# A change to a kernel

A Trainium2 kernel in Tile. Each change is traced through the code before it is run; then its result is given, and at the end why.

## The inputs

From the reference program:

~~~python
kernel_name = 'mk_gnn_ffn_d1_gnn_r16_c94e8f'
~~~

The reference program's inputs, by name, type and shape:

~~~text
x: float32 [3125, 768]
src: int32 [50000]
dst: int32 [50000]
L0_gnn_W1: float32 [768, 768]
L0_gnn_a_src1: float32 [8, 96]
L0_gnn_a_dst1: float32 [8, 96]
L0_gnn_b1: float32 [768]
L0_gnn_W2: float32 [768, 768]
L0_gnn_a_src2: float32 [1, 768]
L0_gnn_a_dst2: float32 [1, 768]
L0_gnn_b2: float32 [768]
L0_ffn_router_w: float32 [8, 768]
L0_ffn_probe_w: float32 [24, 768]
L0_ffn_router_emb: float32 [8, 24]
L0_ffn_fatigue: float32 [8]
L0_ffn_energy: float32 [8]
L0_ffn_w_fast1: float32 [8, 768, 192]
L0_ffn_w_slow1: float32 [8, 768, 192]
L0_ffn_h_fast1: float32 [8, 768, 192]
L0_ffn_m_gate1: float32 [8]
L0_ffn_b1: float32 [8, 192]
L0_ffn_w_fast2: float32 [8, 192, 768]
L0_ffn_w_slow2: float32 [8, 192, 768]
L0_ffn_h_fast2: float32 [8, 192, 768]
L0_ffn_m_gate2: float32 [8]
L0_ffn_b2: float32 [8, 768]
~~~

## The kernel

This version passes the check below. Parts that the changes do not touch are left out, as marked.

~~~python
import math
from contextlib import ExitStack
import numpy as np
import concourse.bass as bass
import concourse.tile as tile
from concourse import mybir
F32 = mybir.dt.float32
F16 = mybir.dt.float16
BF = mybir.dt.bfloat16
I32 = mybir.dt.int32
AF = mybir.ActivationFunctionType
OP = mybir.AluOpType
AX = mybir.AxisListType
PSUM = bass.MemoryType.PSUM
DRAM = bass.MemoryType.DRAM
N = 3125
C = 768
E = 50000
NT = 25
NP = NT * 128
NB = 49
ET = 9
EC = 391
EP = 51456
LO = [0, 0, 8, 16, 24, 32, 40, 40, 40]
WIN = 24
RW = 16 + 2 * C
GW = RW + 32
H1 = 8
# ... lines 30 to 37 stand in the diff
def constants():
    p = np.arange(128)
    c16 = np.zeros((128, 128 + 64 + ET * WIN + 128 + 128 + MT), np.float16)
    c16[:, :128] = np.eye(128)
    c16[:, 128:192] = np.arange(64)
    o = 192 + ET * WIN
    c16[:, 192:o] = (np.array(LO)[:, None] + np.arange(WIN)).reshape(-1)
    c16[:, o:o + 128] = p[:, None] < p[None, :]
    c16[:, o + 128:o + 256] = p
    c16[:, o + 256:] = np.arange(MT)
    c32 = np.zeros((128, 128 + 126 + 126 + 8 + 2 + MT + NT), np.float32)
    c32[:, :128] = np.eye(128)
    j = np.arange(126)
    c32[:, 128:254] = 64 * (j // ET)
    c32[:, 254:380] = np.array(LO)[j % ET]
    c32[:, 380:388] = np.arange(8)
    c32[:, 388] = 128 - p
    c32[:, 389] = p < N - 128 * (NT - 1)
    c32[:, 390:390 + MT] = np.arange(MT)
    c32[:, 390 + MT:] = 31 - np.arange(NT)
    return {"c16": c16, "c32": c32}
class K:
    pass
def build(tc, a, upto=99):
    nc = tc.nc
    V, A, T, G, SY = nc.vector, nc.scalar, nc.tensor, nc.gpsimd, nc.sync
    es = ExitStack()
    with es:
        per = es.enter_context(tc.tile_pool(name="per", bufs=1))
        dram = es.enter_context(tc.tile_pool(name="dram", bufs=1, space=DRAM))
        pstack = es.enter_context(ExitStack())
        gnn = pstack.enter_context(tc.tile_pool(name="gnn", bufs=1, side="right"))
        def dtile(name, shape, dt):
            if name in a:
                return a[name]
            return dram.tile(shape, dt, name=name)
        tab1 = dtile("tab1", [NP, RW // 2], I32)
        tab2 = dtile("tab2", [NP, RW // 2], I32)
        c16 = per.tile([128, 448 + ET * WIN + MT], F16)
        SY.dma_start(c16, a["c16"])
        c32 = per.tile([128, 390 + MT + NT], F32)
        SY.dma_start(c32, a["c32"])
        idh = c16[:, 0:128]
        iota64 = c16[:, 128:192]
        iwin = c16[:, 192:192 + ET * WIN].rearrange("p (t d) -> p t d", t=ET)
        o = 192 + ET * WIN
        tril = c16[:, o:o + 128]
        iota128 = c16[:, o + 128:o + 256]
        iota56h = c16[:, o + 256:]
        idf = c32[:, 0:128]
        iota8 = c32[:, 380:388]
        iota56 = c32[:, 390:390 + MT]
        NFL = 256
        flg = per.tile([128, 2, NFL], F32)
        V.memset(flg, 0.0)
        nflag = [0, 0]
        def flag(kind=0):
            nflag[kind] += 1
            return flg[:, kind, nflag[kind] - 1:nflag[kind]]
        idx = gnn.tile([128, NB * ET], I32)
        drel = gnn.tile([128, NB * ET], F16)
        alall = gnn.tile([128, NT, 16], F32)
        aldm = gnn.tile([128, NB, 2, 2, 16], F16)
        V.memset(aldm, 0.0)
        ones = per.tile([128, 128], F16)
        V.memset(ones, 1.0)
        w2h = gnn.tile([128, 6, C], F16)
        w2l = gnn.tile([128, 6, C], F16)
        v2 = gnn.tile([96, 8, 4], F16)
        rwh = gnn.tile([128, 6, 2, RR], F16)
        w1d = dram.tile([8, 128, W1W], F16, name="w1d")
        w2d = dram.tile([8, 97, W2W], F16, name="w2d")
        tab3 = dtile("tab3", [NP, C], I32)
        rt = per.tile([128, NT, RR], F32)
        rf = per.tile([128, 6, RR], F32)
        b1c = gnn.tile([96, H1], F32)
        SY.dma_start(b1c, a["b1"].rearrange("(h p) -> p h", h=H1))
        lnb = gnn.tile([128, 1], F32)
        V.memset(lnb, 14 * math.log(2.0))
        def rsqrt(out, var, t, scale, eps=1e-5):
# ... lines 118 to 211 left out
        with ExitStack() as p1:
# ... lines 213 to 263 left out
            def prep_w1(k):
# ... lines 265 to 267 left out
                for j in range(2):
                    tm = sb.tile([128, C], F32, name="tm")
                    (V, G)[j].tensor_tensor(tm, w1r[k], avec[:, j], op=OP.mult)
# ... lines 271 to 281 left out
            cnt = one.tile([128, NB + 1], F32)
            cnth = one.tile([128, NB + 1], F16)
            cjunk = one.tile([128, EC], F16)
            stf = one.tile([128, NB + 1], F32)
            sti = one.tile([128, NB + 1], I32)
# ... lines 287 to 291 left out
            def starts():
                V.tensor_copy(cnth, cnt)
                ps = pp.tile([128, NB + 1], F32, name="misc")
# ... lines 295 to 297 left out
                d = one.tile([128, NB], F32)
                V.tensor_tensor(d, stf[:, 1:], stf[:, :NB], op=OP.subtract)
# ... lines 300 to 353 left out
            def moe1(e):
# ... lines 355 to 357 left out
                G.tensor_tensor(r[0], r[0], r[2], op=OP.add)
# ... lines 359 to 363 left out
                SY.dma_start(w1d[e][:, 0:W1W - 192], o.rearrange("p k l c -> p (k l c)"))
            def moe2(e):
# ... lines 366 to 370 left out
                G.tensor_tensor(r[0][0:96], r[0][0:96], r[2][0:96], op=OP.add)
# ... lines 372 to 376 left out
                SY.dma_start(w2d[e], o.rearrange("p k l c -> p (k l c)"))
            def moe_bias():
# ... lines 379 to 385 left out
                G.memset(br, 0.0)
# ... lines 387 to 389 left out
                SY.dma_start(w1d.rearrange("e p c -> p e c")[:, :, W1W - 192:], br)
# ... lines 391 to 443 left out
            for i in range(NT):
# ... lines 445 to 453 left out
                if i < 7:
                    counts(7 * i, min(7 * i + 7, NB))
                if i == 7:
                    counts(NB, NB + 1)
# ... lines 458 to 462 left out
                if 10 <= i < 20:
                    for b in range(5 * (i - 10), min(NB, 5 * (i - 9))):
# ... lines 465 to 511 left out
        for j in range(3):
            g = big[:, j * ET * GW:(j + 1) * ET * GW].rearrange("p (t c) -> p t c", t=ET)
            G.memset(g[:, :, RW:], 0.0)
            GB.append(g)
        w2s = big[0:97, 0:8 * W2W].rearrange("p (e c) -> p e c", e=8)
        w1s = big[:, 8 * W2W:].rearrange("p (e c) -> p e c", e=8)
# ... lines 518 to 521 left out
        for j in range(2):
            r = mid.tile([128, 3, 2, H1], BF, name=f"rd{j}")
            V.memset(r, 0.0)
            RD.append(r)
        later = [[] for _ in range(5)]
        def layer(lp, pp, tab, H, aldm, smm, epi, bg=None, last=None):
# ... lines 528 to 531 left out
            def gather(b, t):
                G.indirect_dma_start(out=GB[b % 3][:, t, 0:RW].bitcast(I32), out_offset=None, in_=tab,
                                     in_offset=bass.IndirectOffsetOnAxis(ap=idx[:, ET * b + t:ET * b + t + 1], axis=0))
            def oh(b):
                OH[b] = lp.tile([128, ET + 1, 64], F16, name="oh", bufs=4)
                V.tensor_tensor(OH[b][:, :ET], iota64[:, None, :].to_broadcast([128, ET, 64]),
                                drel[:, ET * b:ET * b + ET, None].to_broadcast([128, ET, 64]), op=OP.is_equal)
                V.memset(OH[b][:, ET], 0.0)
            def tr(b):
                pt = pp.tile([128, 5, 128], F16, name="pt")
                for j in range(5):
                    T.transpose(pt[:, j, :], OH[b][:, 2 * j:2 * j + 2, :], idh)
                OT[b] = lp.tile([128, 5, 128], F16, name="oT", bufs=3)
                A.activation(OT[b], pt, AF.Copy)
            def ex(b):
                EE[b] = pp.tile([128, 512], F32, name="erz", bufs=2)
                e = EE[b][:, 0:10 * NCH].rearrange("p (j q n) -> p j (q n)", j=5, q=2)
                for j in range(5):
                    for hl in range(2):
                        T.matmul(e[:, j, :], OT[b][:, j, :], aldm[:, b, hl].rearrange("p q n -> p (q n)"),
                                 start=(hl == 0), stop=(hl == 1))
            def wt1(b):
                e = EE[b][:, 0:10 * NCH].rearrange("p (t n) -> p t n", n=NCH)[:, 0:ET]
                g = GB[b % 3][:, :, 0:2 * H].bitcast(F32)
                wk = AL[b] = K()
                u = lp.tile([128, ET, H], F32, name="u")
                V.tensor_tensor(u, e[:, :, 0:H], g, op=OP.add)
                V.scalar_tensor_tensor(u, u, 0.2, u, op0=OP.mult, op1=OP.max)
                V.tensor_tensor(u, u, e[:, :, H:], op=OP.subtract)
                wk.w = lp.tile([128, ET, H], F32, name="w")
                A.activation(wk.w, u, AF.Exp, bias=lnb, scale=2.0 ** -6)
                wk.mk = lp.tile([128, ET, WIN], mybir.dt.int16, name="mk")
                V.tensor_tensor(wk.mk, iwin, drel[:, ET * b:ET * b + ET, None].to_broadcast([128, ET, WIN]),
                                op=OP.is_equal)
                V.tensor_scalar(wk.w, wk.w, 2.0 ** 15, None, op0=OP.min)
                wk.h = lp.tile([128, 2, ET, H], F16, name="wh")
                A.activation(wk.h[:, 0], wk.w, AF.Copy)
                V.tensor_scalar(wk.mk, wk.mk, -1.0, None, op0=OP.mult)
                V.tensor_tensor(wk.h[:, 1], wk.w, wk.h[:, 0], op=OP.subtract)
            def zz(b):
                z = EE[b][:, 400:400 + H]
                wk = AL[b]
                for t in range(ET):
                    for hl in range(2):
                        T.matmul(z, OH[b][:, t:t + 2, :].rearrange("p t d -> p (t d)"), wk.h[:, hl, t, :],
                                 start=(t == 0 and hl == 0), stop=(t == ET - 1 and hl == 1))
            def wt2(b):
                z = EE[b][0:64, 400:400 + H]
                zc = lp.tile([64, H], F32, name="zc")
                V.tensor_scalar(zc, z, 1e-30, None, op0=OP.max)
                V.reciprocal(zc, zc)
                rd = RD[b % 2]
                rb = rd[0:64, :, 0, 0:H]
                V.tensor_copy(rb[:, 0], zc)
                V.tensor_tensor(zc, zc, rb[:, 0], op=OP.subtract)
                V.tensor_copy(rb[:, 1], zc)
                V.tensor_tensor(rb[:, 2], zc, rb[:, 1], op=OP.subtract)
                A.activation(rd[64:128, :, 1, 0:H], rb, AF.Copy)
            def rr(b):
                r = EE[b][:, 320:320 + 10 * H].rearrange("p (j q n) -> p j q n", j=5, q=2)
                for j in range(5):
                    for s in range(3):
                        T.matmul(r[:, j], OT[b][:, j, :], RD[b % 2][:, s, :, 0:H], start=(s == 0), stop=(s == 2))
            def wt3(b):
                r = EE[b][:, 320:320 + 10 * H].rearrange("p (t n) -> p t n", n=H)[:, 0:ET]
                wk = AL[b]
                wk.al = lp.tile([128, ET, H], F32, name="al")
                V.scalar_tensor_tensor(wk.al, wk.w, 2.0 ** 14, r, op0=OP.mult, op1=OP.mult)
                wk.ap = lp.tile([128, ET, 2, H, 2], F16, name="ap")
                A.activation(wk.ap[:, :, 0], wk.al[:, :, :, None].to_broadcast([128, ET, H, 2]), AF.Copy)
            def wt4(b):
                wk = AL[b]
                V.tensor_tensor(wk.ap[:, :, 1], wk.al[:, :, :, None].to_broadcast([128, ET, H, 2]), wk.ap[:, :, 0],
                                op=OP.subtract)
                S[b] = lp.tile([128, ET, 2, H, WIN], F16, name="S")
                V.tensor_tensor(
                    S[b].bitcast(I32).rearrange("p t l h d -> p t (l h) d"),
                    wk.mk.bitcast(I32)[:, :, None, :].to_broadcast([128, ET, 2 * H, WIN // 2]),
                    wk.ap.bitcast(I32).rearrange("p t l h d -> p t (l h) d").to_broadcast([128, ET, 2 * H, WIN // 2]),
                    op=OP.bitwise_and)
            with tc.manual_schedule():
                for b in range(3):
                    for t in range(ET):
                        gather(b, t)
# ... lines 616 to 621 stand in the diff
                    if on(1):
# ... lines 623 to 628 stand in the diff
                        for t in range(0, 4):
                            smm(it, t, S[it])
                            if on(3):
                                gather(it + 3, t)
                    some(2, 1)
                    if on(1):
                        zz(it + 1)
                    if on(3):
                        oh(it + 3)
                    some(0, 1)
                    some(2, 1)
                    if on(1):
                        wt2(it + 1)
                        rr(it + 1)
                    if on(0):
                        for t in range(4, ET):
                            smm(it, t, S[it])
                            if on(3):
                                gather(it + 3, t)
                    some(1, 1)
                    if on(1):
                        wt3(it + 1)
                        wt4(it + 1)
                    some(1, 4)
                    some(3, 3)
                    if on(2):
                        ex(it + 2)
# ... lines 656 to 663 stand in the diff
                    todo = [list(x) for x in later]
                    for x in later:
                        x.clear()
                    def step(n):
                        for f in todo[n]:
                            f()
                        steps[n]()
                    if on(1):
                        wt1(it + 1)
                    step(0)
                    if on(0):
                        for t in range(0, 4):
                            smm(it, t, S[it])
                            if on(3):
                                gather(it + 3, t)
                    if on(1):
                        zz(it + 1)
                    if on(0):
                        for t in range(4, 7):
                            smm(it, t, S[it])
                            if on(3):
                                gather(it + 3, t)
                    if on(3):
                        oh(it + 3)
                    if on(1):
                        wt2(it + 1)
                        rr(it + 1)
                    step(1)
                    if on(1):
                        wt3(it + 1)
                    if on(0):
                        for t in range(7, ET):
                            smm(it, t, S[it])
                            if on(3):
                                gather(it + 3, t)
                    step(2)
                    if on(1):
                        wt4(it + 1)
                    step(3)
                    if on(2):
                        ex(it + 2)
                    if on(3):
                        tr(it + 3)
                    step(4)
        al2 = mid.tile([128, NT, 2], F32)
        with ExitStack() as l1:
            lp = l1.enter_context(tc.tile_pool(name="l1", bufs=2))
            pp = l1.enter_context(tc.tile_pool(name="l1p", bufs=1, space=PSUM))
            Y, VH, VL = {}, {}, {}
            def smm1(b, t, S):
                if t == 0:
                    Y[b] = pp.tile([128, H1, 2, 64], F32, name="Y", bufs=2)
                y, g, lo = Y[b], GB[b % 3], LO[t]
                for h in range(H1):
                    c = 16 + D1 * h
                    T.matmul(y[:, h, :, lo:lo + WIN], g[:, t, c:c + 128], S[:, t, :, h, :],
                             start=(t == 0 and h % 4 == 0), stop=False, skip_group_check=True)
                    T.matmul(y[:, h, 0, lo:lo + WIN], g[:, t, c + C:c + C + 128], S[:, t, 0, h, :],
                             start=False, stop=(t == ET - 1), skip_group_check=True)
            def epi1(b):
                y = Y.pop(b)
                i, par = divmod(b, 2)
                q = K()
                def s0():
                    q.a = lp.tile([96, H1, 64], F32, name="ea")
                    for h in range(H1):
                        A.activation(q.a[:, h], y[0:96, h, 0], AF.Identity, bias=b1c[:, h:h + 1], scale=2.0 ** -20)
                def s1():
                    V.scalar_tensor_tensor(q.a, y[0:96, :, 1], 2.0 ** -20, q.a, op0=OP.mult, op1=OP.add)
                    q.e = lp.tile([96, H1, 64], F32, name="ee")
                    A.activation(q.e, q.a, AF.Exp)
                def s2():
                    V.tensor_scalar(q.a, q.a, 0.0, -1.0, op0=OP.max, op1=OP.add)
                def s3():
                    V.scalar_tensor_tensor(q.a, q.e, 1.0, q.a, op0=OP.min, op1=OP.add)
                    if par == 0:
                        VH[i] = lp.tile([96, H1, 128], F16, name="vh")
                        VL[i] = lp.tile([96, H1, 128], F16, name="vl")
                        if b == NB - 1:
                            V.memset(VH[i], 0.0)
# ... lines 744 to 748 left out
                def s4():
                    if par == 0 and b < NB - 1:
# ... lines 751 to 772 left out
                    later[1].append(lo)
                    later[3].append(fin)
                return [s0, s1, s2, s3, s4]
            layer(lp, pp, tab1, H1, aldm, smm1, epi1)
        def drive(gen, bg):
            def run():
                try:
                    bg[next(gen)].append(run)
# ... lines 781 to 784 left out
        for ph in range(2):
            m = (MA, MT - MA)[ph]
# ... lines 787 to 791 left out
            LS.append(q)
        def lists(one, bank, ph):
            n, m, L = (PA, NT)[ph], (MA, MT - MA)[ph], LS[ph]
# ... lines 795 to 822 left out
            while d < n + 1:
# ... lines 824 to 844 left out
            if ph == 0:
                V.tensor_scalar(rse, ts, -1.0, float(MA), op0=OP.mult, op1=OP.add)
# ... lines 847 to 898 left out
                                slt[:, n0:n0 + w, None].to_broadcast([128, w, m]), op=OP.is_equal)
                V.tensor_tensor(om[:, 0:w], oe[:, 0:w, None, :].to_broadcast([128, w, 4, m]),
                                vx[:, n0:n0 + w, :, None].to_broadcast([128, w, 4, m]), op=OP.mult)
                yield 2
                acc = bank()[:, 0:4 * m]
                for x in range(w):
                    T.matmul(acc, op_[:, x], om[:, x].rearrange("p a b -> p (a b)"), start=(x == 0), stop=(x == w - 1))
                yield 3
                af = ac.rearrange("p a b -> p (a b)")
                if n0 == 0:
                    V.tensor_copy(af, acc)
                else:
                    V.tensor_tensor(af, af, acc, op=OP.add)
            R = NP if ph else 128 * PA
            V.scalar_tensor_tensor(ac[:, 0], ac[:, 0], 128.0, ac[:, 1], op0=OP.mult, op1=OP.add)
            V.tensor_scalar(L.idm, ac[:, 0], -1.0, 4096.0, op0=OP.mult, op1=OP.add)
            V.tensor_scalar(ac[:, 0], ac[:, 0], float(4096 - R + 1), None, op0=OP.max)
            V.tensor_scalar(L.idg, ac[:, 0], -1.0, 4096.0, op0=OP.mult, op1=OP.add)
            V.tensor_tensor(L.gs, ac[:, 2], ac[:, 3], op=OP.add)
            V.tensor_scalar(L.gs, L.gs, 2.0 ** -24, None, op0=OP.mult)
        alm2 = mid.tile([128, NB, 2, 2, 2], F16)
        V.memset(alm2, 0.0)
        with ExitStack() as l2:
            one = l2.enter_context(tc.tile_pool(name="l2c", bufs=1))
            pp = l2.enter_context(tc.tile_pool(name="l2q", bufs=1, space=PSUM))
            mx = one.tile([128, 2], F32)
            M2 = one.tile([128, 2], F32)
            V.tensor_reduce(mx[:, 0:1], al2[:, :, 0], op=OP.max, axis=AX.X)
            V.tensor_reduce(mx[:, 1:2], al2[:, :, 0], op=OP.min, axis=AX.X)
            V.tensor_scalar(mx[:, 1:2], mx[:, 1:2], -1.0, None, op0=OP.mult)
            colmax(one, pp, M2, mx, 2)
            V.tensor_tensor(mx[:, 0:1], M2[:, 0:1], M2[:, 1:2], op=OP.add)
            V.tensor_scalar(flag(1), mx[:, 0:1], 64.0 * 11.0, None, op0=OP.is_gt)
            alm = one.tile([128, NT, 2], F32)
            almh = one.tile([128, 2, NT, 2], F16)
            V.tensor_copy(alm[:, :, 0], al2[:, :, 1])
            V.tensor_scalar(alm[:, :, 1], al2[:, :, 1], M2[:, 0:1], None, op0=OP.add)
            V.scalar_tensor_tensor(alm[:, :, 1], alm[:, :, 1], 0.2, alm[:, :, 1], op0=OP.mult, op1=OP.max)
            V.tensor_copy(almh[:, 0], alm)
            V.scalar_tensor_tensor(almh[:, 1], alm, 1.0, almh[:, 0], op0=OP.mult, op1=OP.subtract, accum_out=flag())
            for hl in range(2):
                for par in range(2):
                    for q in range(2):
                        nb = NT - par
                        (SY, A)[hl].dma_start(alm2[64 * q:64 * q + 64, par::2, hl, q, :],
                                              almh[64 * par:64 * par + 64, hl, 0:nb, :])
        out = a["out"]
        with ExitStack() as l2:
            lp = l2.enter_context(tc.tile_pool(name="l2", bufs=2))
            one = l2.enter_context(tc.tile_pool(name="l2d", bufs=1))
            pp = l2.enter_context(tc.tile_pool(name="l2p", bufs=1, space=PSUM))
            b2b = one.tile([128, C], F32)
            t = a["b2"]
            A.dma_start(b2b, bass.AP(tensor=t.tensor, offset=t.offset, ap=[[0, 128], [1, C]]))
            tn2 = one.tile([128, 3, 5], F32)
            mv2 = one.tile([128, NT, 2], F32)
            rs2 = one.tile([128, NT], F32)
            nm2 = one.tile([128, NT], F32)
            Y, YH, YL, XB = {}, {}, {}, {}
            def smm2(b, t, S):
                if t == 0:
                    Y[b] = pp.tile([128, 6, 64], F32, name="Y", bufs=2)
                y, g, lo = Y[b], GB[b % 3], LO[t]
                for k in range(6):
                    c = 16 + 128 * k
                    for j, (cc, hl) in enumerate(((c, 0), (c, 1), (c + C, 0))):
                        T.matmul(y[:, k, lo:lo + WIN], g[:, t, cc:cc + 128], S[:, t, hl, 0, :],
                                 start=(t == 0 and k == 0 and j == 0), stop=(t == ET - 1 and j == 2),
                                 skip_group_check=True)
            bg = [[], [], [], []]
            LG = 3
            Q = {}
            def pair(i):
                q = Q[i] = K()
                def w2mm(k0):
                    if k0 == 0:
                        q.ps = pp.tile([128, 1024], F32, name="X")
                    for k in range(k0, k0 + 3):
                        for j, (y, w) in enumerate(((YH[i], w2h), (YH[i], w2l), (YL[i], w2h))):
                            for n0, n1 in ((0, 512), (512, C)):
                                T.matmul(q.ps[:, n0:n1], y[:, k, :], w[:, k, n0:n1], start=(k == 0 and j == 0),
                                         stop=(k == 5 and j == 2))
                    if k0 == 3:
                        bg[1].append(x1)
                def x1():
                    q.x = lp.tile([128, C], F32, name="x1", bufs=LG + 2)
                    V.scalar_tensor_tensor(q.x, q.ps[:, 0:C], 2.0 ** -14, XB.pop(i), op0=OP.mult, op1=OP.add)
                    SY.dma_start(out[128 * i:128 * i + 128, :], q.x)
                    bg[1].append(stats)
                def stats():
                    st = lp.tile([128, 2, 6], F32, name="st")
                    V.bn_stats(st[:, 0], q.x[:, 0:384])
                    V.bn_stats(st[:, 1], q.x[:, 384:768])
                    V.bn_aggr(mv2[:, i], st)
                    if (i % LG == LG - 1 and i < 21) or i in (22, 23, 24):
                        g = i // LG * LG if i < 23 else i
                        rsqrt(rs2[:, g:i + 1], mv2[:, g:i + 1, 1], tn2, 16.0)
                        V.scalar_tensor_tensor(nm2[:, g:i + 1], mv2[:, g:i + 1, 0], -1.0, rs2[:, g:i + 1],
                                               op0=OP.mult, op1=OP.mult)
                        for j in range(g, i + 1):
                            bg[1].append(Q[j].ln)
                            bg[1].append(Q[j].lo)
                def ln():
                    q.n = lp.tile([128, C], F32, name="xn")
                    A.activation(q.n, q.x, AF.Identity, scale=rs2[:, i:i + 1], bias=nm2[:, i:i + 1])
                    q.t = lp.tile([128, 2 * C], F16, name="xr", bufs=3)
                    A.activation(q.t[:, 0:C], q.n, AF.Copy)
                def lo():
                    V.tensor_tensor(q.t[:, C:], q.n, q.t[:, 0:C], op=OP.subtract)
                    SY.dma_start(tab3[128 * i:128 * i + 128, :], q.t.bitcast(I32))
                    q.T = lp.tile([128, 12, 128], F16, name="xT")
                    bg[2].append(lambda: tr(0))
                    bg[2].append(lambda: tr(6))
                    bg[2].append(rtr)
                q.ln, q.lo = ln, lo
                def tr(k0):
                    pt = pp.tile([128, 6, 128], F16, name="pt")
                    for k in range(6):
                        T.transpose(pt[:, k, :], q.t[:, 128 * (k0 + k):128 * (k0 + k) + 128], idh)
                    A.activation(q.T[:, k0:k0 + 6], pt, AF.Copy)
                def rtr():
                    r = pp.tile([128, 512], F32, name="rt")
                    for k in range(6):
                        for j, (xl, hl) in enumerate(((0, 0), (0, 1), (6, 0))):
                            T.matmul(r[:, 0:RR], q.T[:, k + xl, :], rwh[:, k, hl], start=(k == 0 and j == 0),
                                     stop=(k == 5 and j == 2))
                    A.activation(rt[:, i], r[:, 0:RR], AF.Copy)
                    if i == PA - 1:
                        bg[3].append(drive(first(), bg))
                bg[0].append(lambda: w2mm(0))
                bg[0].append(lambda: w2mm(3))
            def epi2(b):
                y = Y.pop(b)
                i, par = divmod(b, 2)
                s = slice(64 * par, 64 * par + 64)
                if par == 0:
                    YH[i] = lp.tile([128, 6, 128], F16, name="yh")
                    YL[i] = lp.tile([128, 6, 128], F16, name="yl")
                    XB[i] = lp.tile([128, C], F32, name="xb")
                    SY.dma_start(XB[i], a["x"][128 * i:128 * i + 128, :])
                    if b == NB - 1:
                        V.memset(YH[i], 0.0)
                        V.memset(YL[i], 0.0)
                A.activation(YH[i][:, :, s], y, AF.Copy, scale=2.0 ** -14)
                def lo():
                    V.scalar_tensor_tensor(YL[i][:, :, s], y, 2.0 ** -14, YH[i][:, :, s], op0=OP.mult,
                                           op1=OP.subtract, accum_out=flag())
                    if par == 0:
                        bg[1].append(lambda: V.tensor_tensor(XB[i], XB[i], b2b, op=OP.add))
                    if par == 1 or b == NB - 1:
                        pair(i)
                bg[1].insert(0, lo)
            q3 = one.tile([128, NT, 24], F32)
            tn3 = one.tile([128, 3, NT], F32)
            gn = route_const(mid, tn3, q3)
            def first():
                yield from route_part(one, rt, gn, tn3, q3, roh, rgt, 0, PA)
                yield from lists(one, lambda: pp.tile([128, 512], F32, name="rt"), 0)
# ... lines 1057 to 1065 stand in the diff
        if "d_al2" in a:
            SY.dma_start(a["d_al2"], al2)
            SY.dma_start(a["d_flg2"], flg.rearrange("p a b -> p (a b)"))
        if upto == 2:
            return
        if upto == 3:
            return
        pstack.close()
        with ExitStack() as m:
            one = m.enter_context(tc.tile_pool(name="moc", bufs=1))
            sb = m.enter_context(tc.tile_pool(name="mo", bufs=2))
            pp = m.enter_context(tc.tile_pool(name="mop", bufs=1, space=PSUM))
            on16 = one.tile([128, 128], F16)
            G.memset(on16, 0.0)
            G.memset(on16[0:1], 16.0)
            G.memset(on16[32:33], 16.0)
            HT, S1 = [], []
            for j in range(2):
                h = one.tile([97, 2, 2, 128], F16, name=f"HT{j}")
                G.memset(h, 0.0)
                G.memset(h[96:97, 0, 0], 64.0)
                HT.append(h)
            for j in range(3):
                h = one.tile([128, W1W + 32], F16, name=f"S1{j}")
                G.memset(h[:, W1W:], 0.0)
                S1.append(h)
            yp = pp.tile([128, 2, C], F32, name="yp")
            q3 = one.tile([128, NT, 24], F32)
            tn3 = one.tile([128, 3, NT], F32)
            XG, S2, XT2 = {}, {}, {}
            def lst(t):
                return (LS[0], t, 128 * PA) if t < MA else (LS[1], t - MA, NP)
            def gather(t):
                L, u, R = lst(t)
                XG[t] = sb.tile([128, 2 * C], F16, name="xg", bufs=7)
                G.indirect_dma_start(out=XG[t].bitcast(I32), out_offset=None, in_=tab3[0:R],
                                     in_offset=bass.IndirectOffsetOnAxis(ap=L.idg[:, u:u + 1], axis=0))
            def stage(t):
                L, u, R = lst(t)
                S2[t] = sb.tile([97, W2W], F16, name="s2", bufs=4)
                r = V.value_load(L.ei[0:1, u:u + 1], min_val=0, max_val=7)
                V.tensor_copy(S1[t % 3][:, 0:W1W], w1s[:, bass.ds(r, 1), :].rearrange("p a b -> p (a b)"))
                V.tensor_copy(S2[t], w2s[:, bass.ds(r, 1), :].rearrange("p a b -> p (a b)"))
            def tr(t):
                pt = pp.tile([128, 16, 128], F16, name="pt")
                xg = XG.pop(t)
                for k in range(12):
                    T.transpose(pt[:, k + (2 if k > 5 else 0), :], xg[:, 128 * k:128 * k + 128], idh)
                XT2[t] = sb.tile([128, 12, 128], F16, name="xT")
                A.activation(XT2[t][:, 0:6], pt[:, 0:6], AF.Copy)
                A.activation(XT2[t][:, 6:12], pt[:, 8:14], AF.Copy)
            def mm1(t):
                hp = pp.tile([128, 2, 256], F32, name="hp", bufs=2)
                s1, xT = S1[t % 3], XT2.pop(t)
                for c in range(2):
                    for k in range(6):
                        for j, (hl, xl) in enumerate(((0, 0), (0, 6), (1, 0))):
                            o = (2 * k + hl) * 192 + 96 * c
                            T.matmul(hp[:, c, 0:128], s1[:, o:o + 128], xT[:, k + xl, :], start=(k == 0 and j == 0),
                                     stop=False)
                    o = 12 * 192 + 96 * c
                    T.matmul(hp[:, c, 0:128], s1[:, o:o + 128], on16, start=False, stop=True)
                rl = sb.tile([96, 2, 128], F32, name="rl")
                A.activation(rl, hp[0:96, :, 0:128], AF.Relu, scale=2.0 ** -9)
                hq = sb.tile([96, 2, 128], F32, name="hq")
                V.tensor_tensor(hq, rl, rl, op=OP.mult)
                ht = HT[t % 2]
                A.activation(ht[0:96, 0], hq, AF.Copy)
                V.scalar_tensor_tensor(ht[0:96, 1], hq, 1.0, ht[0:96, 0], op0=OP.mult, op1=OP.subtract,
                                       accum_out=flag()[0:96])
            def mm2(t):
                L, u, R = lst(t)
                y, ht, s2 = yp[:, t % 2], HT[t % 2], S2.pop(t)
                cs = ((0, 512), (512, C)) if t % 2 == 0 else ((0, 256), (256, C))
                for c in range(2):
                    for j, (hl, wl) in enumerate(((0, 0), (0, 1), (1, 0))):
                        for n0, n1 in cs:
                            o = (2 * c + wl) * C
                            T.matmul(y[:, n0:n1], ht[:, hl, c, :], s2[:, o + n0:o + n1], start=(c == 0 and j == 0),
                                     stop=(c == 1 and j == 2))
                ys = sb.tile([128, C], F32, name="ys", bufs=4)
                A.activation(ys, y, AF.Copy, scale=L.gs[:, u:u + 1])
                G.indirect_dma_start(out=out[0:R], out_offset=bass.IndirectOffsetOnAxis(ap=L.idm[:, u:u + 1], axis=0),
                                     in_=ys, in_offset=None, compute_op=OP.add, bounds_check=R - 1, oob_is_err=False)
            def second():
                yield from route_part(one, rt, gn, tn3, q3, roh, rgt, PA, NT)
                yield from lists(one, lambda: pp.tile([128, 512], F32, name="rt"), 1)
            with tc.manual_schedule():
                bg = [[], [], [], []]
                bg[3].append(drive(second(), bg))
                for t in range(-6, MT):
                    on = lambda d: 0 <= t + d < MT
                    def more(n):
                        for _ in range(n):
                            for k in (2, 3):
                                if bg[k]:
                                    bg[k].pop(0)()
                                    break
                    if on(6):
                        if t + 6 == MA:
# ... lines 1166 to 1198 left out
def slow(tc, a, dram, c16, c32, rf, route, rsqrt):
    nc = tc.nc
    V, A, T, G, SY = nc.vector, nc.scalar, nc.tensor, nc.gpsimd, nc.sync
# ... lines 1202 to 1263 left out
    def gat(H, bias, last):
        D = C // H
        with ExitStack() as m:
# ... lines 1267 to 1274 left out
            with tc.For_i(0, NT, 1) as b:
# ... lines 1276 to 1278 left out
                with tc.For_i(0, EC, 1) as t:
# ... lines 1280 to 1288 left out
                    G.indirect_dma_start(out=g, out_offset=None, in_=sh,
                                         in_offset=bass.IndirectOffsetOnAxis(ap=ix[:, 0], axis=0))
                    dd = sb.tile([128, 8], F32, name="dd")
                    G.indirect_dma_start(out=dd, out_offset=None, in_=sd,
# ... lines 1293 to 1468 left out
~~~

## The check

Each version is built for the chip and then run in the instruction-level simulator with its race detector on. The run must end, and the outputs must be finite and agree with the reference within bounds. A version can fail by a data race, a semaphore race, a deadlock, NaN or inf, wrong values, a read of memory that it has not written, or a refusal by the build. The simulator fills memory that was never written with NaN and refuses most reads of bytes that still belong to an earlier tile. Tile gives a tile its slot at its first write; tiles of one tag take their slots in the order in which the code first writes them, while other ready work may be reordered; a deadlock over slots is found when the kernel is built.

## Change 1, to the kernel above

~~~diff
--- before.py
+++ after.py
@@ -30,8 +30,8 @@
 D1 = 96
 CAP = ET * 128
 MT = 56
-PA = 16
-MA = 25
+PA = 15
+MA = -(-(256 * PA - 8 * 127) // 128)
 W1W = 6 * 2 * 192 + 192
 W2W = 4 * C
 RR = 41
@@ -616,6 +616,10 @@
                 for it in range(-3, NB + 2 if bg else -3):
                     on = lambda d: 0 <= it + d < NB
                     def some(k, n):
+                        if it in (NB - 2, NB - 1):
+                            if k != 1:
+                                return
+                            n = 1
                         while bg[k] and n > 0:
                             bg[k].pop(0)()
                             n -= 1
@@ -623,6 +627,10 @@
                         wt1(it + 1)
                     if it == NB:
                         last()
+                        while bg[0] or bg[1]:
+                            some(0, 2)
+                            while bg[1]:
+                                some(1, 1)
                     if on(-1):
                         epi(it - 1)
                     if on(0):
@@ -656,8 +664,9 @@
                     if on(3):
                         tr(it + 3)
                 while bg and any(bg):
-                    for k in range(4):
-                        some(k, 1)
+                    for k in (0, 0, 1, 1, 1, 2, 3):
+                        if bg[k]:
+                            bg[k].pop(0)()
                 for it in range(-3, -3 if bg else NB + 4):
                     on = lambda d: 0 <= it + d < NB
                     steps = epi(it - 1) if on(-1) else [lambda: None] * 5
@@ -1057,9 +1066,9 @@
             def last():
                 for e, w in [(0, 1), (5, 2), (6, 2), (7, 2)] + [(e, 1) for e in range(1, 8)] + [(e, 2) for e in range(5)]:
                     if w == 1:
-                        A.dma_start(w1s[:, e], w1d[e])
+                        G.dma_start(w1s[:, e], w1d[e])
                     else:
-                        A.dma_start(w2s[:, e], w2d[e])
+                        G.dma_start(w2s[:, e], w2d[e])
             layer(lp, pp, tab2, 1, alm2, smm2, epi2, bg, last)
         if "d_rt" in a:
             SY.dma_start(a["d_rt"], rt)
~~~

### Trace

1. The diff by hunk.
 - Constants: PA goes from 16 to 15. MA goes from 25 to -(-(3840-1016)//128) = -(-2824//128) = 23. They touch `LS` shapes, `128 * PA`, `bg[3].append(drive(first(), bg))` and the phase split.
 - `some`: for `it` 47 and 48 (NB = 49) only queue 1 is served, one item per call.
 - `it == NB`: after `last()`, a loop empties `bg[0]` and `bg[1]`. Tags touched: X, x1, st, xn, xr, xT.
 - Tail loop: the popping order becomes (0,0,1,1,1,2,3).
 - `last`: sixteen loads into `w1s`/`w2s` move from the A queue to the G queue.

2. Constants. The first 15 node tiles hold 1920 rows and 3840 assignments. Eight experts can leave at most 8*127 = 1016 in part tiles, so at least 2824 assignments lie in full tiles, which is 22.06 and hence 23 full tiles. The old pair checks the same way: 4096-1016 = 3080, 24.06, hence 25. Phase 1 has m = 56-23 = 33, and `4 * m` = 132 fp32 fits one 512-column bank. `while d < n + 1` has n+1 = 16 rather than 17, so if d doubles from 1 there are four trips instead of five. The body is left out, so whether the parity matters cannot be read.

3. `last` on G. Is a plain HBM to SBUF load legal there? The Trainium skill's DMA page lists loads from GpSimd as SWDGE, and no cast occurs (F16 to F16). `w1s` and `w2s` lie in `big`, over the GB buffers: 24576 + 19968 columns against 27*1584 = 42768. The last gathers are issued at `it` = 45 (b = 48), and the last `smm` at `it` = 48. Both precede `last()`, and Tile orders the write after those reads through tracked accesses. G then waits for PE work that is already issued earlier, so no cycle comes from here.

4. Queue timing. For odd b = 2i+1, `epi` runs at `it` = 2i+2 and inserts `lo` at the front of `bg[1]`. `some(1, 1)` runs it, and `pair(i)` appends two items to `bg[0]`. That is after this trip's `some(0, 1)`, so `w2mm(0)` runs at `it` = 2i+3 and `w2mm(3)` at 2i+4. For i = 20 these are trips 43 and 44. At 44, `some(1, 4)` can at best run x1(20), stats(20), ln(18), lo(18), since i % 3 == 2 releases 18, 19 and 20.

5. Trip 45: the two `some(2, 1)` calls run tr(0) and tr(6) of tile 18. `some(1, 1)` runs lo of b = 44, and `some(1, 4)` runs ln19, lo19, ln20, lo20. `w2mm(0)` of tile 21 runs. Trip 46: `some(2, 1)` runs rtr18, then tr(0) of 19. `w2mm(3)` of 21 runs; `some(1, 1)` gives pair(22); `some(1, 4)` runs the XB add of 22, x1(21) and stats(21). Tile 21 alone releases nothing, since 21 % 3 = 0. The `bg[2]` queue now holds tr(6) of 19, rtr19, tr(0) and tr(6) of 20, rtr20. Any routing item from `drive` in that queue can only leave it longer.

6. Trips 47 and 48 under the new guard: `some(2, 1)` and `some(0, 1)` return at once. Queue 1 gets two pops per trip: lo of b = 46 and XB add of 23, then lo of b = 47, which calls pair(23). At the entry of `it` = 49, `bg[0]` holds four items (tiles 22 and 23) and `bg[2]` is unchanged.

7. Does the drain at `it` = 49 fit the slots? Trip one: `some(0, 2)` emits w2mm of 22, and the inner loop emits x1(22) and stats(22). The test `i in (22, 23, 24)` with g = 21 appends ln21, lo21, ln22, lo22, all emitted by the same `while bg[1]`. Trip two does the same for 23: x1, stats, ln23, lo23. No line in this drain pops `bg[2]`.

8. The x1 tag has LG+2 = 5 slots. Tiles 21, 22 and 23 need three, so it holds. X has one slot, and x1(22) reads it out before w2mm of 23 is emitted. The xT tiles are first written in `tr`, so `lo` alone takes no xT slot.

9. The xr tag: `q.t = lp.tile([128, 2 * C], F16, name="xr", bufs=3)`, first written by ln, last read by the transposes of `tr(6)`. Tiles 19 and 20 still owe reads in `bg[2]`; ln21 takes the third slot. ln22 needs the slot of 19, whose last reader tr(6) of 19 comes later in the code. ln23 needs the slot of 20, whose readers come later still.

10. Can PE simply run ahead and free them? The block is under `tc.manual_schedule()`, taken here as keeping the written order on each engine. For ln22 alone, yes: tr(6) of 19 on PE needs only pt, which A emptied earlier. For ln23, PE must finish the transposes of tile 20. These follow rtr19 on PE, which reads `q.T` of 19. That is filled by `A.activation(q.T[:, k0:k0 + 6], pt, AF.Copy)` of tr(6) of 19, emitted after ln23 on A. The Trainium skill's TensorE page gives ScalarE a strict FIFO queue and keeps matmuls in program order. So ln23 waits for PE, PE waits for the A copy, and the copy stands behind ln23. The circle is closed.

11. Remaining places. The tail loop tests `if bg[k]` before each pop, so no empty pop occurs; it comes after the circle. `epi(48)` follows the drain and adds only more work.

12. Weighing: the constants agree with the full-tile bound and the G loads are ordered. The xr circle follows from counts that extra backlog only worsens, and is met while slots are assigned, before any value could be wrong. The remaining doubt is whether the builder may move the ready transposes ahead inside the manual schedule. The forecast is a deadlock over the slots of xr.

Verdict before the run: it deadlocks (chance of passing: 14 in 100).

### Result

The version deadlocked.

~~~text
DeadlockException: Deadlock detected!
Tile xr_33427 (needed by I-33428, InstActivation from kernel.py::1014) is waiting for a slot of tag 'xr' (without tag= or offset=, a tile's tag is its name) of pool 'l2' (bufs=3); all of that tag's slots are held by xr_32525, xr_33355, xr_33362.
If the tiles on a line above must be live at the same time, raise bufs= for their tag or give some of them another tag.
  line 1474, in kernel: with tile.TileContext(nc) as tc:
~~~

## Trying a fix

Step 10 found it: xr_33427 is tile 23's; 33355 and 33362, seven apart, match tiles 21 and 22, and xr_32525 tile 20, filling bufs=3. The drain must serve `bg[2]`, with `bg[3]` after each pop so routing also frees the single rt slot.

~~~diff
--- before.py
+++ after.py
@@ -631,4 +631,7 @@
                             some(0, 2)
                             while bg[1]:
+                                while bg[2]:
+                                    some(2, 1)
+                                    some(3, 1)
                                 some(1, 1)
                     if on(-1):
~~~

Every ln in the drain now finds `bg[2]` empty, so the transposes of all earlier tiles precede it and at most one older xr slot is still owed. Each rtr or routing matmul is followed at once by its reader, which frees rt. The routing generator may run far inside the drain, but its instructions stay in program order. What remains open is the left-out scan after `while d < n + 1`, now four trips, and buffers sized for m = 33. Chance of passing: 77 in 100.

The patched version passed the check.

The run confirms that the drain lacked the pops of `bg[2]`; the version passes, though not run on a chip. The patch cures the fault with more order than needed: by the order of the code, popping `bg[2]` no further than tile 20's readers before `ln` of 23 would break this circle, which no run tried. It gives up leaving tiles 19 to 22 and their routing work to later trips. The `bg[3]` pop rests partly on left-out routing lines, and no run tested it alone.

## Why change 1 failed

The deciding rule is the message's: a new tile of a tag waits while all its slots are held. A reader frees a slot only if its engine can reach it, and under `tc.manual_schedule()` the written order stands. Before the change `bufs=3` was the same, but no drain ran ahead: each trip served `bg[2]`, and the tail took one item from each queue in turn.

On a chip. The build stops while the instructions are being ordered, so no program exists and nothing reaches a chip.

The trace in hindsight. The forecast was right. Steps 9 and 10 decided it, and a recount of steps 4 to 7 gives the same queues: `w2mm(3)` of 21 at trip 46, four items in `bg[0]` at 49. Step 10 assumed that `tc.manual_schedule()` keeps the written order on each engine; the deadlock bears that out for A. Tile 19 is not among the holders, so PE had done `tr(6)` of 19, yet A did not take its copy out of `pt` ahead of the waiting `ln` of 23. Step 5 set aside routing items in `bg[2]`, whose generator is partly left out; the holders suggest that they did not alter the count. Step 2 left the scan after `while d < n + 1` open; the patched version passed with `PA` at 15, so the scan gave no wrong value in the check. That it makes four trips, as the try says, holds only if `d` doubles from 1, which the left-out lines do not show.

To carry over. Where a change runs some work queues ahead of another inside a manual schedule, count the slots of each tag written there against the tiles whose last readers come later in the code, and see whether those readers wait for work that stands behind the waiting write on its engine.
